# A change to a kernel

A Trainium2 kernel in raw Bass for eight cores. Each change is traced through the code before it is run; then its result is given, and at the end why.

## The inputs

From the reference program:

~~~python
kernel_name = 'mk_seq_preln_d1_jaxref_1024_ae75c6'
def setup_inputs(seed: int = 0):
    np.random.seed(seed)
    _w = jnp.asarray
    def _L0_attn_setup():
        import jax, jax.numpy as jnp
        import numpy as np
        N_HEADS = 16
        SCALE = 8.0
        key = jax.random.key(seed)
        k1, k2, k3, k4 = jax.random.split(key, 4)
        b, n, d_model, inner = (8, 2048, 1024, 1024)
        x = jax.random.normal(k1, (b, n, d_model), dtype=jnp.float32)
        Wqkv = jax.random.normal(k2, (3 * inner, d_model), dtype=jnp.float32) * (1.0 / np.sqrt(d_model))
        Wproj = jax.random.normal(k3, (d_model, inner), dtype=jnp.float32) * (1.0 / np.sqrt(inner))
        bproj = jax.random.normal(k4, (d_model,), dtype=jnp.float32) * 0.01
        return {'x': x, 'Wqkv': Wqkv, 'Wproj': Wproj, 'bproj': bproj}
    _L0_attn_in = _L0_attn_setup()
    def _L0_ffn_setup():
        import jax, jax.numpy as jnp
        import numpy as np
        HIDDEN = 1024
        INNER = 4096
        def _weight_quant(w):
            scale = 1.0 / jnp.clip(jnp.mean(jnp.abs(w)), 1e-05)
            wq = jnp.clip(jnp.round(w * scale), -1.0, 1.0) / scale
            return w + jax.lax.stop_gradient(wq - w)
        def _act_quant(x):
            scale = 127.0 / jnp.clip(jnp.max(jnp.abs(x), axis=-1, keepdims=True), 1e-05)
            xq = jnp.clip(jnp.round(x * scale), -128.0, 127.0) / scale
            return x + jax.lax.stop_gradient(xq - x)
        def _bitlinear(x, w):
            return jnp.einsum('bsi,oi->bso', _act_quant(x), _weight_quant(w))
        key = jax.random.key(seed)
        k0, k1, k2, k3 = jax.random.split(key, 4)
        x = jax.random.normal(k0, (4, 2048, HIDDEN), dtype=jnp.float32)
        w_gate = jax.random.normal(k1, (INNER, HIDDEN), dtype=jnp.float32) / np.sqrt(HIDDEN)
        w_up = jax.random.normal(k2, (INNER, HIDDEN), dtype=jnp.float32) / np.sqrt(HIDDEN)
        w_down = jax.random.normal(k3, (HIDDEN, INNER), dtype=jnp.float32) / np.sqrt(INNER)
        return {'x': x, 'w_gate': w_gate, 'w_up': w_up, 'w_down': w_down}
    _L0_ffn_in = _L0_ffn_setup()
    _d = {
        "L0_attn_x": _L0_attn_in["x"],
        "L0_attn_Wqkv": _L0_attn_in["Wqkv"],
        "L0_attn_Wproj": _L0_attn_in["Wproj"],
        "L0_attn_bproj": _L0_attn_in["bproj"],
        "L0_ffn_w_gate": _L0_ffn_in["w_gate"],
        "L0_ffn_w_up": _L0_ffn_in["w_up"],
        "L0_ffn_w_down": _L0_ffn_in["w_down"],
    }
    _x0 = _d["L0_attn_x"]
    _d["L0_attn_x"] = jax.random.normal(jax.random.fold_in(jax.random.key(seed), 1), (32, 2048, 1024), dtype=_x0.dtype)
    del _x0
    return _d
~~~

## The kernel

This version passes the check below. Parts that the changes do not touch are left out, as marked.

~~~python
import numpy as np
import ml_dtypes
import concourse.bass as bass
import concourse.mybir as mybir
from concourse.bass_utils import run_bass_kernel_spmd
# ... lines 6 to 11 stand in the diff
MAGIC = float(np.float32(1.5 * 2.0 ** 23))
NEG = -30080.0
EPS = 1e-5
D = 1024
FI = 4096
TOK = 512
NSUB = 4
NGRP = TOK // 8
# ... lines 20 to 34 left out
def build_nc(nt):
    n_tok = nt * TOK
    nc = bass.Bass("TRN2", target_bir_lowering=False)
    x_h = nc.dram_tensor("x", [n_tok, D], F32, kind="ExternalInput").ap()
    wqkvT_h = nc.dram_tensor("wqkvT", [D, 3 * D], F32, kind="ExternalInput").ap()
    wprojT_h = nc.dram_tensor("wprojT", [D, D], F32, kind="ExternalInput").ap()
    bproj_h = nc.dram_tensor("bproj", [1, D], F32, kind="ExternalInput").ap()
    wgT_h = nc.dram_tensor("wgT", [D, FI], F32, kind="ExternalInput").ap()
    wuT_h = nc.dram_tensor("wuT", [D, FI], F32, kind="ExternalInput").ap()
# ... lines 44 to 53 stand in the diff
    mask_h = nc.inline_tensor(mask_np, name="c_mask_h").ap()
    onesr_h = nc.inline_tensor(ones_row_np, name="c_onesr_h").ap()
    onesc_h = nc.inline_tensor(ones_col_np, name="c_onesc_h").ap()
# ... lines 57 to 69 stand in the diff
    with ExitStack() as ctx:
        e = ctx.enter_context
        c_id = e(nc.sbuf_tensor("c_id", [128, 128], BF16))
        c_sw = e(nc.sbuf_tensor("c_sw", [128, 128], BF16))
        c_1r = e(nc.sbuf_tensor("c_1r", [1, 128], BF16))
        c_1c = e(nc.sbuf_tensor("c_1c", [128, 1], F32))
        c_1rf = e(nc.sbuf_tensor("c_1rf", [1, 128], F32))
        wsc = e(nc.sbuf_tensor("wsc", [128, 4], F32))
# ... lines 78 to 90 stand in the diff
            "t_qkv", "c_qkvev", "t_ksw", "v_ksw",
# ... lines 92 to 116 stand in the diff
        atsb0 = e(nc.sbuf_tensor("atsb0", [128, 512], BF16))
        v8sb0 = e(nc.sbuf_tensor("v8sb0", [128, 256], BF16))
        AB = (nc.sbuf_base + 31) // 32 * 32
        KB = 1024
        def at(name, shape, dtype, off):
# ... lines 122 to 128 stand in the diff
        x_sb = [at(f"x_sb{i}", [128, 4096], F32, 64 * KB + 16 * KB * i) for i in range(2)]
        xn_tm = at("xn_tm", [128, 4096], BF16, 96 * KB)
        xn_fm = at("xn_fm", [128, 4096], BF16, 104 * KB)
        attn_fm = at("attn_fm", [128, 4096], BF16, 112 * KB)
        qt = at("qt", [128, 4096], BF16, 120 * KB)
# ... lines 134 to 152 left out
        asb = [asb0, asb1, asb2, asb3]
        atsb = [atsb0, atsb1, atsb2, atsb3]
# ... lines 155 to 176 stand in the diff
            sync.dma_start(out=c_sw[:], in_=swap_h).then_inc(SM["s_wa"], 16)
            sync.dma_start(out=c_mask[:], in_=mask_h).then_inc(SM["s_wa"], 16)
            sync.dma_start(out=c_1r[:], in_=onesr_h).then_inc(SM["s_wa"], 16)
            sync.dma_start(out=c_1c[:], in_=onesc_h).then_inc(SM["s_wa"], 16)
            sync.dma_start(out=c_1rf[:], in_=onesrf_h).then_inc(SM["s_wa"], 16)
# ... lines 182 to 190 left out
            for j in range(NPC):
# ... lines 192 to 197 left out
                sync.dma_start(out=dstv, in_=psrc).then_inc(SM["s_st2a" if j % 2 == 0 else "s_st2b"], 16)
            for i in range(nt):
                if i >= 2:
                    sync.wait_ge(SM["v_pe"], 8 * (i - 1))
                src = x_h[i * TOK:(i + 1) * TOK, :].rearrange("(s p) d -> p s d", p=128)
                dst = x_sb[i % 2][:].rearrange("p (s d) -> p s d", s=NSUB)
# ... lines 204 to 240 stand in the diff
            g.dma_start(out=wprojT[:].rearrange("p (m f) -> p m f", m=8),
                        in_=wprojT_h.rearrange("(m p) f -> p m f", p=128)).then_inc(SM["s_wag"], 16)
            g.dma_start(out=bproj[:], in_=bproj_h).then_inc(SM["s_wag"], 16)
# ... lines 244 to 251 stand in the diff
                g.wait_ge(SM["v_pe"], 8 * (i + 1))
# ... lines 253 to 271 stand in the diff
            t.wait_ge(SM["s_wag"], 16 * 3)
            t.matmul(P[0][0:1, 0:NPC], c_1c[:], acc_sb[:], start=True, stop=True).then_inc(SM["t_sums"], 1)
            t.wait_ge(SM["v_scales"], 1)
            t.matmul(P[1][:, 0:3], c_1rf[0:1, :], sums_sb[0:1, 8:11], start=True, stop=True).then_inc(SM["g_bc"], 1)
            for i in range(nt):
                t.wait_ge(SM["c_xn"], i + 1)
                for b in range(8):
# ... lines 279 to 290 left out
                    for kk in range(4):
                        mc = q * 4 + kk
                        ins = t.matmul(P[[2, 3, 0, 1][b % 4]][:, kk * 128:(kk + 1) * 128],
# ... lines 294 to 299 left out
                for c in range(24):
                    if i * 24 + c >= 2:
                        t.wait_ge(SM["c_qkvev"], i * 24 + c - 1)
                    for m in range(8):
                        ins = t.matmul(P[2 + c % 2][:],
# ... lines 305 to 314 left out
                def t_at(bb):
                    ib = i * NBAT + bb
                    BA = P[6] if (bb % 2 == 0 or bb == NBAT - 1) else P[0]
# ... lines 318 to 367 left out
                for bb in range(NBAT):
                    ib = i * NBAT + bb
                    Sb = P[4 + bb % 2]
                    BV = P[7] if (bb % 2 == 0 or bb == NBAT - 1) else P[1]
# ... lines 372 to 376 left out
                    for g4 in range(4):
                        G = bb * 4 + g4
# ... lines 379 to 398 left out
                    for g4 in range(4):
                        G = bb * 4 + g4
# ... lines 401 to 403 left out
                        ins = t.matmul(BV[64:128, g4 * 64:(g4 + 1) * 64], vt[64:128, qs],
# ... lines 405 to 422 left out
                t_at(NBAT - 1)
                t_av(NBAT - 2)
# ... lines 425 to 506 stand in the diff
                sc.activation(lns[:, 24:28], lns[:, 20:24], AF.Sqrt).then_inc(SM["c_sq"], 1)
            c_sqrt(0)
            for i in range(nt):
                for b in range(8):
                    s2, q = b // 2, b % 2
                    sc.wait_ge(SM["t_xnT"], i * 8 + b + 1)
                    dst = xn_fm[:].rearrange("p (mc t) -> p mc t", mc=8)[
                        :, q * 4:(q + 1) * 4, s2 * 128:(s2 + 1) * 128]
                    srcv = P[[2, 3, 0, 1][b % 4]][:].rearrange("p (mc4 t) -> p mc4 t", mc4=4)
                    sc.copy(dst, srcv).then_inc(SM["c_xnfm"], 1)
                for c in range(24):
                    sc.wait_ge(SM["t_qkv"], i * 24 + c + 1)
                    src = P[2 + c % 2][:].rearrange("p (G tb) -> p G tb", G=NGRP)
                    if c < 8:
                        dst = qt[:].rearrange("p (G c3 tb) -> p G c3 tb", G=NGRP, c3=8)[:, :, c, :]
                        ins = sc.mul(dst, src, 0.125)
                    elif c < 16:
                        dst = kt[:].rearrange("p (G c3 tb) -> p G c3 tb", G=NGRP, c3=8)[:, :, c - 8, :]
                        ins = sc.copy(dst, src)
                    else:
                        dst = vt[:].rearrange("p (G c3 tb) -> p G c3 tb", G=NGRP, c3=8)[:, :, c - 16, :]
                        ins = sc.copy(dst, src)
# ... lines 529 to 531 left out
                def sc_atev(bb):
                    ib = i * NBAT + bb
                    BA = P[6] if (bb % 2 == 0 or bb == NBAT - 1) else P[0]
# ... lines 535 to 538 left out
                def sc_avev(bb):
                    ib = i * NBAT + bb
                    BV = P[7] if (bb % 2 == 0 or bb == NBAT - 1) else P[1]
                    sc.wait_ge(SM["t_AV"], ib + 1)
                    srcv = BV[:, 256:512].rearrange("p (g4 c8 tb) -> p g4 c8 tb", g4=4, c8=8)
                    dst = attn_fm[:].rearrange("p (c8 t) -> p c8 t", c8=8)[
                        :, :, bb * 32:(bb + 1) * 32].rearrange("p c8 (g4 tb) -> p g4 c8 tb", g4=4)
                    sc.copy(dst, srcv).then_inc(SM["c_AVev"], 1)
                for bb in range(NBAT):
                    ib = i * NBAT + bb
                    BV = P[7] if (bb % 2 == 0 or bb == NBAT - 1) else P[1]
# ... lines 550 to 554 left out
                    for g4 in range(4):
                        ins = sc.activation(esb[bb % 2][:, g4 * 128:(g4 + 1) * 128],
# ... lines 557 to 559 left out
                    ins.then_inc(SM["c_E"], 1)
                    sc.wait_ge(SM["t_V8"], ib + 1)
                    if ib >= 4:
                        sc.wait_ge(SM["t_AV"], ib - 3)
                    sc.copy(v8sb[bb % 4][:], BV[:, 0:256]).then_inc(SM["c_V8ev"], 1)
# ... lines 565 to 568 left out
                sc_atev(NBAT - 2)
                sc_avev(NBAT - 3)
# ... lines 571 to 617 stand in the diff
            STT = v.scalar_tensor_tensor
            v.wait_ge(SM["t_sums"], 1)
            v.tensor_copy(sums_sb[0:1, 0:NPC], P[0][0:1, 0:NPC])
# ... lines 621 to 625 left out
            TS(sums_sb[0:1, 51:53], sums_sb[0:1, 48:50], 1.0 / (D * FI), 1e-5, ALU.mult, ALU.max)
            TS(sums_sb[0:1, 53:54], sums_sb[0:1, 50:51], 1.0 / (FI * D), 1e-5, ALU.mult, ALU.max)
            v.drain()
            v.reciprocal(sums_sb[0:1, 8:11], sums_sb[0:1, 51:54]).then_inc(SM["v_scales"], 1)
# ... lines 630 to 635 stand in the diff
                if j >= 2:
                    v.wait_ge(SM[f"s_qo{j % 2}"], 16 * (j // 2))
                TS(qtmp[:, 0:w], stage[j % 2][:, 0:w], wsc[:, sw_col(j):sw_col(j) + 1],
                   MAGIC, ALU.mult, ALU.add).then_inc(SM["v_stg"], 1)
# ... lines 640 to 646 stand in the diff
                ro = 36 if i % 2 == 0 else 44
                v.wait_ge(SM[f"s_x{i % 2}"], 16 * (i // 2 + 1))
                for s2 in range(NSUB):
                    xs = xb[:, s2 * 1024:(s2 + 1) * 1024]
# ... lines 651 to 677 left out
                for s2 in range(NSUB):
                    ins = TS(xn_tm[:, s2 * 1024:(s2 + 1) * 1024],
# ... lines 680 to 685 left out
            for i in range(nt):
# ... lines 687 to 692 left out
                def v_s1(bb):
# ... lines 694 to 701 left out
                    v.reduce_max(lns[:, mx], s1f[bb % 2][:].rearrange("p (g c) -> p g c", g=4),
                                 axis=AX.X, negate=True).then_inc(SM["v_S2"], 1)
# ... lines 704 to 716 left out
                def v_pevac(s, pc):
# ... lines 718 to 724 left out
                    STT(xnew_sb[i % 2][:, s * 1024 + pc * 512: s * 1024 + (pc + 1) * 512],
                        (P[4 + pc] if s == 3 else P[2 + j % 2])[:], 1.0,
                        xb[:, s * 1024 + pc * 512: s * 1024 + (pc + 1) * 512],
                        ALU.mult, ALU.add).then_inc(SM["v_pe"], 1)
# ... lines 729 to 739 left out
                v_pevac(2, 0)
# ... lines 741 to 862 stand in the diff
        block.scalar(scalar_body)
# ... lines 864 to 900 left out
    nt = per_core // TOK
# ... lines 902 to 912 left out
~~~

## The check

Each version is built for the chip and then run in the instruction-level simulator with its race detector on. The run must end, and the outputs must be finite and agree with the reference within bounds. A version can fail by a data race, a semaphore race, a deadlock, NaN or inf, wrong values, a read of memory that it has not written, or a refusal by the build. The simulator fills memory that was never written with NaN and refuses most reads of bytes that still belong to an earlier tile. The race detector takes semaphore waits and drains, with what follows from them, as order. Queue order serves between TensorE's matmuls and transposes, except in the row-tile case below; on another engine it does not order a compute instruction's write after an earlier compute instruction's read, whatever the distance. It also counts as data races, when nothing orders them, two engines on one PSUM bank and 32-partition quadrant, reads included; two matmuls from different row tiles of one tiling mode into one bank and quadrant; and two Pool instructions in which different Q7 cores both read or both write the same 16 partitions, the cores being counted from each operand's start partition. A wait on an engine's compute instruction covers its earlier compute instructions. Most reads of SBUF or PSUM bytes last written under another tensor's name are refused, padding included.

## Change 1, to the kernel above

~~~diff
--- before.py
+++ after.py
@@ -6,6 +6,7 @@
 from contextlib import ExitStack
 F32 = mybir.dt.float32
 BF16 = mybir.dt.bfloat16
+FP8 = mybir.dt.float8e4
 ALU = mybir.AluOpType
 AF = mybir.ActivationFunctionType
 AX = mybir.AxisListType
@@ -44,10 +45,10 @@
     wdT_h = nc.dram_tensor("wdT", [FI, D], F32, kind="ExternalInput").ap()
     out_h = nc.dram_tensor("out", [n_tok, D], F32, kind="ExternalOutput").ap()
     xnew_h = nc.dram_tensor("xnew_scr", [n_tok, D], F32).ap()
-    hq_h = nc.dram_tensor("hq_scr", [nt * NSUB, 128, FI], BF16).ap()
-    wgq_h = nc.dram_tensor("wgq_scr", [D, FI], BF16).ap()
-    wuq_h = nc.dram_tensor("wuq_scr", [D, FI], BF16).ap()
-    wdq_h = nc.dram_tensor("wdq_scr", [FI, D], BF16).ap()
+    wgq_h = nc.dram_tensor("wgq_scr", [8, 128, FI], FP8).ap()
+    wuq_h = nc.dram_tensor("wuq_scr", [8, 128, FI], FP8).ap()
+    wdq_h = nc.dram_tensor("wdq_scr", [128, 32 * D], FP8).ap()
+    ntot = nt * NSUB
     ident_np, swap_np, mask_np, ones_row_np, ones_col_np = _consts()
     ident_h = nc.inline_tensor(ident_np, name="c_ident_h").ap()
     swap_h = nc.inline_tensor(swap_np, name="c_swap_h").ap()
@@ -57,13 +58,13 @@
     onesrf_h = nc.inline_tensor(np.ones((1, 128), dtype=np.float32), name="c_onesrf_h").ap()
     def piece_desc(j):
         if j < 8:
-            return wgT_h[j * 128:(j + 1) * 128, :], wgq_h[j * 128:(j + 1) * 128, :], FI
+            return wgT_h[j * 128:(j + 1) * 128, :], wgq_h[:, :, j * 512:(j + 1) * 512].rearrange("c p f -> p c f"), FI
         if j < 16:
             k = j - 8
-            return wuT_h[k * 128:(k + 1) * 128, :], wuq_h[k * 128:(k + 1) * 128, :], FI
+            return wuT_h[k * 128:(k + 1) * 128, :], wuq_h[:, :, k * 512:(k + 1) * 512].rearrange("c p f -> p c f"), FI
         k = j - 16
         src = wdT_h[k * 512:(k + 1) * 512, :].rearrange("(s p) f -> p s f", p=128)
-        dst = wdq_h[k * 512:(k + 1) * 512, :].rearrange("(s p) f -> p s f", p=128)
+        dst = wdq_h[:, k * 4096:(k + 1) * 4096]
         return src, dst, FI
     def sw_col(j):
         return 0 if j < 8 else (1 if j < 16 else 2)
@@ -78,13 +79,15 @@
         sums_sb = e(nc.sbuf_tensor("sums_sb", [1, 64], F32))
         acc_sb = e(nc.sbuf_tensor("acc_sb", [128, NPC], F32))
         gam = e(nc.sbuf_tensor("gam", [128, 64], F32))
-        agm = e(nc.sbuf_tensor("agm", [128, 8], F32))
+        agm = e(nc.sbuf_tensor("agm", [128, 4], F32))
+        wm127 = e(nc.sbuf_tensor("wm127", [128, 4], F32))
         lns = e(nc.sbuf_tensor("lns", [128, 72], F32))
         ln2 = e(nc.sbuf_tensor("ln2", [128, 96], F32))
         P = [e(nc.psum_tensor(f"pb{i}", [128, 512], F32)) for i in range(8)]
         sem_names = [
-            "s_wa", "s_wag", "s_stg0", "s_stg1", "s_st2a", "s_st2b", "s_qo0", "s_qo1", "s_x0", "s_x1", "s_wb1", "s_wb2",
-            "s_xno0", "s_xno1", "s_xni0", "s_xni1", "s_xni2", "s_hqo0", "s_hqo1", "s_hqia", "s_hqib", "s_xnia", "s_xnib",
+            "s_wa", "s_wag", "s_stg0", "s_stg1", "s_st2a", "s_st2b", "s_qo0", "s_qo1", "s_x0", "s_x1",
+            "s_xno0", "s_xno1", *[f"s_wg{c}" for c in range(8)], *[f"s_wu{c}" for c in range(8)],
+            *[f"s_wd{c}" for c in range(4)], *[f"s_xb{c}" for c in range(5)],
             "s_out0", "s_out1", "g_bc",
             "c_abs", "t_sums", "v_scales", "v_stg", "v_q",
             "v_st1", "c_sq", "v_ln", "c_xn", "t_xnT", "c_xnfm",
@@ -92,25 +95,11 @@
             "t_S", "v_S2", "c_E", "v_A",
             "t_At", "c_Atev", "t_V8", "c_V8ev", "t_AV", "c_AVev",
             "t_pj", "v_pe",
-            "v_st2", "c_sq2", "v_xq", "t_xqT", "c_xqfm",
-            "t_g", "c_g", "t_u", "c_u", "v_M", "v_hq", "t_hqT", "c_hqfm",
+            "v_st2", "g_rs", "v_xq", "t_xqT", "a_xq",
+            "t_g", "a_silu", "t_u", "v_m", "v_hq", "t_hqT", "a_hq",
             "t_d", "v_o",
         ]
         SM = {n: e(nc.semaphore(n)) for n in sem_names}
-        DU = {}
-        def dmax(eng, out, in_, semname):
-            ins = eng.dma_start(out=out, in_=in_).then_inc(SM[semname], 16)
-            tot = 0
-            for u in ins.ins.sync.on_update:
-                if u.id == SM[semname].num:
-                    tot += u.update_value
-            if semname in DU:
-                assert DU[semname] == tot, (semname, DU[semname], tot)
-            else:
-                DU[semname] = tot
-            return ins
-        def du(semname):
-            return DU[semname]
         s1f0 = e(nc.sbuf_tensor("s1f0", [128, 512], F32))
         esb0 = e(nc.sbuf_tensor("esb0", [128, 512], F32))
         asb0 = e(nc.sbuf_tensor("asb0", [128, 512], BF16))
@@ -122,7 +111,7 @@
             assert AB + off + _bytes(shape, dtype) <= 229344, (name, off)
             return nc.alloc_sbuf_tensor_at(name, shape, dtype, offset=AB + off)
         def _bytes(shape, dtype):
-            esz = 4 if dtype == F32 else 2
+            esz = {F32: 4, BF16: 2, FP8: 1}[dtype]
             return shape[1] * esz
         wqkvT = at("wqkvT_sb", [128, 8 * 3072], BF16, 0)
         wprojT = at("wprojT_sb", [128, 8 * 1024], BF16, 48 * KB)
@@ -155,22 +144,21 @@
         v8sb = [v8sb0, v8sb1, v8sb2, v8sb3]
         stage = [at(f"stage{i}", [128, FI], F32, 120 * KB + 16 * KB * i) for i in range(2)]
         qtmp = at("qtmp", [128, FI], F32, 152 * KB)
-        qout = [at(f"qout{i}", [128, FI], BF16, 168 * KB + 8 * KB * i) for i in range(2)]
-        wgq = at("wgq_sb", [128, 8 * FI], BF16, 0)
-        wuq = at("wuq_sb", [128, 8 * FI], BF16, 64 * KB)
-        xnsub = [at(f"xnsub{i}", [128, 1024], F32, 128 * KB + 4 * KB * i) for i in range(2)]
-        xqm = at("xqm", [128, 1024], F32, 136 * KB)
-        xq_tm = [at(f"xq_tm{i}", [128, 1024], BF16, 140 * KB + 2 * KB * i) for i in range(3)]
-        xq_fm = [at(f"xq_fm{i}", [128, 1024], BF16, 146 * KB + 2 * KB * i) for i in range(2)]
-        silug = [at(f"silug{i}", [128, 512], F32, 150 * KB + 2 * KB * i) for i in range(2)]
-        u_sb = [at(f"u_sb{i}", [128, 512], F32, 154 * KB + 2 * KB * i) for i in range(2)]
-        m_sb = at("m_sb", [128, FI], F32, 158 * KB)
-        hq_tm = at("hq_tm", [128, FI], BF16, 174 * KB)
-        hq_fm = [at(f"hq_fm{i}", [128, FI], BF16, 182 * KB + 8 * KB * i) for i in range(2)]
-        wdq = at("wdq_sb", [128, 32 * 1024], BF16, 0)
-        hq_in = [at(f"hq_in{i}", [128, FI], BF16, 64 * KB + 8 * KB * i) for i in range(2)]
-        xnsub2 = [at(f"xnsub2{i}", [128, 1024], F32, 80 * KB + 4 * KB * i) for i in range(2)]
-        out_sb = [at(f"out_sb{i}", [128, 1024], F32, 88 * KB + 4 * KB * i) for i in range(2)]
+        qjunk = at("qjunk", [128, FI], BF16, 168 * KB)
+        qout = [at(f"qout{i}", [128, FI], FP8, 168 * KB + 4 * KB * i) for i in range(2)]
+        wg_sb = [at(f"wg{c}", [128, FI], FP8, 4 * KB * c) for c in range(8)]
+        wu_sb = [at(f"wu{c}", [128, FI], FP8, 32 * KB + 4 * KB * c) for c in range(8)]
+        wd_sb = [at(f"wd{c}", [128, 8 * D], FP8, 64 * KB + 8 * KB * c) for c in range(4)]
+        m_sb = [at(f"m{i}", [128, FI], F32, 96 * KB + 16 * KB * i) for i in range(2)]
+        hq_tm = at("hq_tm", [128, FI], BF16, 128 * KB)
+        hq_fm = [at(f"hq_fm{i}", [128, FI], BF16, 136 * KB + 8 * KB * i) for i in range(2)]
+        silug = [at(f"silug{i}", [128, 512], F32, 152 * KB + 2 * KB * i) for i in range(2)]
+        xq_tm = [at(f"xq_tm{i}", [128, D], BF16, 156 * KB + 2 * KB * i) for i in range(2)]
+        xq_fm = [at(f"xq_fm{i}", [128, D], BF16, 160 * KB + 2 * KB * i) for i in range(2)]
+        xnb = [at(f"xnb{i}", [128, D], F32, 164 * KB + 4 * KB * i) for i in range(5)]
+        outb = [at(f"outb{i}", [128, D], F32, 184 * KB + 4 * KB * i) for i in range(2)]
+        xc = at("xc", [128, D], F32, 192 * KB)
+        PG, PU, PD, PT = [P[0], P[1]], [P[2], P[3]], [P[4], P[5]], [P[6], P[7]]
         block = e(nc.Block())
         def sync_body(sync):
             sync.dma_start(out=c_id[:], in_=ident_h).then_inc(SM["s_wa"], 16)
@@ -204,37 +192,35 @@
                 sync.dma_start(out=dst, in_=src).then_inc(SM[f"s_x{i % 2}"], 16)
             sync.wait_ge(SM["s_qo0"], 16 * (NPC // 2))
             sync.wait_ge(SM["s_qo1"], 16 * (NPC // 2))
+            sync.wait_ge(SM["t_qkv"], 24 * nt)
+            sync.wait_ge(SM["c_qkvev"], 24 * nt)
+            for c in range(2):
+                sync.dma_start(out=wg_sb[c][:], in_=wgq_h[c]).then_inc(SM[f"s_wg{c}"], 16)
             sync.wait_ge(SM["v_pe"], 8 * nt)
-            sync.wait_ge(SM["c_AVev"], 16 * nt)
             sync.wait_ge(SM["s_xno0"], 16 * ((nt + 1) // 2))
             sync.wait_ge(SM["s_xno1"], 16 * (nt // 2))
-            sync.dma_start(out=wgq[:].rearrange("p (m f) -> p m f", m=8),
-                           in_=wgq_h.rearrange("(m p) f -> p m f", p=128)).then_inc(SM["s_wb1"], 16)
-            sync.dma_start(out=wuq[:].rearrange("p (m f) -> p m f", m=8),
-                           in_=wuq_h.rearrange("(m p) f -> p m f", p=128)).then_inc(SM["s_wb1"], 16)
-            for i in range(nt):
-                for s in range(NSUB):
-                    k = i * NSUB + s
-                    if k >= 2:
-                        sync.wait_ge(SM["v_xq"], k - 1)
-                    sync.wait_ge(SM[f"s_xno{i % 2}"], 16 * (i // 2 + 1))
-                    src = xnew_h[i * TOK + s * 128: i * TOK + (s + 1) * 128, :]
-                    sync.dma_start(out=xnsub[k % 2][:], in_=src).then_inc(SM[f"s_xni{k % 2}"], 16)
-            sync.wait_ge(SM["s_hqo0"], 16 * (nt * NSUB // 2))
-            sync.wait_ge(SM["s_hqo1"], 16 * (nt * NSUB // 2))
-            sync.dma_start(out=wdq[:].rearrange("p (m f) -> p m f", m=32),
-                           in_=wdq_h.rearrange("(m p) f -> p m f", p=128)).then_inc(SM["s_wb2"], 16)
-            for i in range(nt):
-                for s in range(NSUB):
-                    k = i * NSUB + s
-                    if k >= 2:
-                        sync.wait_ge(SM["v_o"], 2 * (k - 1))
-                    src = xnew_h[i * TOK + s * 128: i * TOK + (s + 1) * 128, :]
-                    sync.dma_start(out=xnsub2[k % 2][:], in_=src).then_inc(SM["s_xnia" if k % 2 == 0 else "s_xnib"], 16)
-                    if k >= 2:
-                        sync.wait_ge(SM["t_d"], 2 * (k - 1))
-                    sync.wait_ge(SM[f"s_hqo{k % 2}"], 16 * (k // 2 + 1))
-                    sync.dma_start(out=hq_in[k % 2][:], in_=hq_h[k, :, :]).then_inc(SM["s_hqia" if k % 2 == 0 else "s_hqib"], 16)
+            def load_xn(k):
+                if k >= 5:
+                    sync.wait_ge(SM["v_o"], 2 * (k - 4))
+                sync.dma_start(out=xnb[k % 5][:], in_=xnew_h[k * 128:(k + 1) * 128, :]).then_inc(SM[f"s_xb{k % 5}"], 16)
+            load_xn(0)
+            for c in range(8):
+                if c >= 2:
+                    sync.dma_start(out=wg_sb[c][:], in_=wgq_h[c]).then_inc(SM[f"s_wg{c}"], 16)
+                sync.dma_start(out=wu_sb[c][:], in_=wuq_h[c]).then_inc(SM[f"s_wu{c}"], 16)
+            for k in range(1, min(3, ntot)):
+                load_xn(k)
+            for c in range(4):
+                sync.dma_start(out=wd_sb[c][:], in_=wdq_h[:, c * 8192:(c + 1) * 8192]).then_inc(SM[f"s_wd{c}"], 16)
+            for k in range(ntot + 2):
+                if k + 3 < ntot:
+                    load_xn(k + 3)
+                if k >= 2:
+                    kd = k - 2
+                    sync.wait_ge(SM["v_o"], 2 * (kd + 1))
+                    sync.dma_start(out=out_h[kd * 128:(kd + 1) * 128, :], in_=outb[kd % 2][:]).then_inc(SM[f"s_out{kd % 2}"], 16)
+            sync.wait_ge(SM["s_out0"], 16 * ((ntot + 1) // 2))
+            sync.wait_ge(SM["s_out1"], 16 * (ntot // 2))
         def gpsimd_body(g):
             g.dma_start(out=wqkvT[:].rearrange("p (m f) -> p m f", m=8),
                         in_=wqkvT_h.rearrange("(m p) f -> p m f", p=128)).then_inc(SM["s_wag"], 16)
@@ -244,8 +230,8 @@
             for j in range(NPC):
                 psrc, pdst, w = piece_desc(j)
                 outv = qout[j % 2][:, 0:w]
-                if j >= 16:
-                    outv = outv.rearrange("p (s f) -> p s f", s=4)
+                if j < 16:
+                    outv = outv.rearrange("p (c f) -> p c f", c=8)
                 g.wait_ge(SM["v_q"], j + 1)
                 g.dma_start(out=pdst, in_=outv).then_inc(SM[f"s_qo{j % 2}"], 16)
             for i in range(nt):
@@ -253,19 +239,11 @@
                 dst = xnew_h[i * TOK:(i + 1) * TOK, :].rearrange("(s p) d -> p s d", p=128)
                 srcv = xnew_sb[i % 2][:].rearrange("p (s d) -> p s d", s=NSUB)
                 g.dma_start(out=dst, in_=srcv).then_inc(SM[f"s_xno{i % 2}"], 16)
-            for i in range(nt):
-                for s in range(NSUB):
-                    k = i * NSUB + s
-                    g.wait_ge(SM["c_hqfm"], 8 * (k + 1))
-                    g.dma_start(out=hq_h[k, :, :], in_=hq_fm[k % 2][:]).then_inc(SM[f"s_hqo{k % 2}"], 16)
-            for i in range(nt):
-                for s in range(NSUB):
-                    k = i * NSUB + s
-                    g.wait_ge(SM["v_o"], 2 * (k + 1))
-                    dst = out_h[i * TOK + s * 128: i * TOK + (s + 1) * 128, :]
-                    g.dma_start(out=dst, in_=out_sb[k % 2][:]).then_inc(SM[f"s_out{k % 2}"], 16)
-            g.wait_ge(SM["s_out0"], 16 * (nt * NSUB // 2))
-            g.wait_ge(SM["s_out1"], 16 * (nt * NSUB // 2))
+            for k in range(ntot):
+                L = 48 * (k % 2)
+                g.wait_ge(SM["v_st2"], k + 1)
+                g.tensor_scalar(ln2[:, L + 3:L + 4], ln2[:, L + 1:L + 2], EPS, -0.5,
+                                ALU.add, ALU.pow).then_inc(SM["g_rs"], 1)
         def tensor_body(t):
             t.wait_ge(SM["c_abs"], NPC)
             t.wait_ge(SM["s_wa"], 16 * 6)
@@ -425,82 +403,89 @@
                 t_av(NBAT - 1)
                 t_proj(3, 0)
                 t_proj(3, 1)
-            t.wait_ge(SM["s_wb1"], 32)
-            ntot_t = nt * NSUB
-            def xqT(k):
+            def xqT(k, b):
                 t.wait_ge(SM["v_xq"], k + 1)
-                for b in range(2):
-                    if k >= 2:
-                        t.wait_ge(SM["c_hqfm"], 8 * (k - 1))
-                    for kk in range(4):
-                        j = b * 4 + kk
-                        ins = t.matmul(P[6 + b][:, kk * 128:(kk + 1) * 128],
-                                       xq_tm[k % 3][:, j * 128:(j + 1) * 128], c_id[:],
-                                       start=True, stop=True)
-                    ins.then_inc(SM["t_xqT"], 1)
-            xqT(0)
-            def hqT(k, b):
-                t.wait_ge(SM["v_hq"], 2 * k + (1 if b < 4 else 2))
-                if b < 2 and k + 1 < ntot_t:
-                    t.wait_ge(SM["c_xqfm"], 2 * (k + 1) + 1 + b)
-                elif k * 8 + b >= 2:
-                    t.wait_ge(SM["c_hqfm"], k * 8 + b - 1)
+                if k >= 2:
+                    t.wait_ge(SM["a_hq"], 8 * (k - 2) + 7 + b)
+                elif k == 1:
+                    t.wait_ge(SM["a_xq"], b + 1)
                 for kk in range(4):
                     j = b * 4 + kk
-                    ins = t.matmul(P[6 + b % 2][:, kk * 128:(kk + 1) * 128],
-                                   hq_tm[:, j * 128:(j + 1) * 128], c_id[:],
-                                   start=True, stop=True)
+                    ins = t.matmul(PT[b][:, kk * 128:(kk + 1) * 128],
+                                   xq_tm[k % 2][:, j * 128:(j + 1) * 128], c_id[:], start=True, stop=True)
+                ins.then_inc(SM["t_xqT"], 1)
+            def hqT(k, b):
+                t.wait_ge(SM["v_hq"], 4 * k + b // 2 + 1)
+                if b >= 2:
+                    t.wait_ge(SM["a_hq"], 8 * k + b - 1)
+                elif k + 1 < ntot:
+                    t.wait_ge(SM["a_xq"], 2 * (k + 1) + b + 1)
+                else:
+                    t.wait_ge(SM["a_hq"], 8 * (k - 1) + 7 + b)
+                for kk in range(4):
+                    j = b * 4 + kk
+                    ins = t.matmul(PT[b % 2][:, kk * 128:(kk + 1) * 128],
+                                   hq_tm[:, j * 128:(j + 1) * 128], c_id[:], start=True, stop=True)
                 ins.then_inc(SM["t_hqT"], 1)
-            for i in range(nt):
-                for s in range(NSUB):
-                    k = i * NSUB + s
-                    t.wait_ge(SM["c_xqfm"], 2 * (k + 1))
-                    for pc in range(8):
-                        jg = k * 8 + pc
-                        if jg >= 3:
-                            t.wait_ge(SM["c_g"], jg - 2)
-                        for m in range(8):
-                            ins = t.matmul(P[[2, 3, 0][jg % 3]][:],
-                                           xq_fm[k % 2][:, m * 128:(m + 1) * 128],
-                                           wgq[:, m * FI + pc * 512: m * FI + (pc + 1) * 512],
-                                           start=(m == 0), stop=(m == 7))
-                        ins.then_inc(SM["t_g"], 1)
-                        if jg >= 3:
-                            t.wait_ge(SM["c_u"], jg - 2)
-                        for m in range(8):
-                            ins = t.matmul(P[[4, 5, 1][jg % 3]][:],
-                                           xq_fm[k % 2][:, m * 128:(m + 1) * 128],
-                                           wuq[:, m * FI + pc * 512: m * FI + (pc + 1) * 512],
-                                           start=(m == 0), stop=(m == 7))
-                        ins.then_inc(SM["t_u"], 1)
-                        if k >= 1:
-                            hqT(k - 1, pc)
-                    if k + 1 < ntot_t:
-                        xqT(k + 1)
-            for b in range(8):
-                hqT(ntot_t - 1, b)
-            t.wait_ge(SM["s_wb2"], 16)
-            for i in range(nt):
-                for s in range(NSUB):
-                    k = i * NSUB + s
-                    t.wait_ge(SM["s_hqia" if k % 2 == 0 else "s_hqib"], 16 * (k // 2 + 1))
-                    for pc in range(2):
-                        j = k * 2 + pc
-                        if j >= 4:
-                            t.wait_ge(SM["v_o"], j - 3)
-                        for m in range(32):
-                            ins = t.matmul(P[j % 4][:],
-                                           hq_in[k % 2][:, m * 128:(m + 1) * 128],
-                                           wdq[:, m * 1024 + pc * 512: m * 1024 + (pc + 1) * 512],
-                                           start=(m == 0), stop=(m == 31))
-                        ins.then_inc(SM["t_d"], 1)
+            def gate(k, pc):
+                jg = k * 8 + pc
+                if pc == 0:
+                    t.wait_ge(SM["a_xq"], 2 * (k + 1))
+                if k == 0:
+                    t.wait_ge(SM[f"s_wg{pc}"], 16)
+                if jg >= 2:
+                    t.wait_ge(SM["a_silu"], jg - 1)
+                for m in range(8):
+                    ins = t.matmul(PG[jg % 2][:], xq_fm[k % 2][:, m * 128:(m + 1) * 128],
+                                   wg_sb[pc][:, m * 512:(m + 1) * 512], start=(m == 0), stop=(m == 7))
+                ins.then_inc(SM["t_g"], 1)
+            def up(k, pc):
+                jg = k * 8 + pc
+                if k == 0:
+                    t.wait_ge(SM[f"s_wu{pc}"], 16)
+                if jg >= 2:
+                    t.wait_ge(SM["v_m"], jg - 1)
+                for m in range(8):
+                    ins = t.matmul(PU[jg % 2][:], xq_fm[k % 2][:, m * 128:(m + 1) * 128],
+                                   wu_sb[pc][:, m * 512:(m + 1) * 512], start=(m == 0), stop=(m == 7))
+                ins.then_inc(SM["t_u"], 1)
+            def down(k, pc):
+                pcd, q = pc // 4, pc % 4
+                if pc == 0:
+                    t.wait_ge(SM["a_hq"], 8 * (k + 1))
+                if k == 0:
+                    t.wait_ge(SM[f"s_wd{q}"], 16)
+                if q == 0 and k >= 1:
+                    t.wait_ge(SM["v_o"], 2 * (k - 1) + pcd + 1)
+                for m in range(8 * q, 8 * q + 8):
+                    ins = t.matmul(PD[pcd][:], hq_fm[k % 2][:, m * 128:(m + 1) * 128],
+                                   wd_sb[q][:, (m - 8 * q) * 1024 + pcd * 512:(m - 8 * q) * 1024 + (pcd + 1) * 512],
+                                   start=(m == 0), stop=(m == 31))
+                if q == 3:
+                    ins.then_inc(SM["t_d"], 1)
+            xqT(0, 0)
+            xqT(0, 1)
+            for k in range(ntot + 2):
+                for pc in range(8):
+                    if k < ntot:
+                        gate(k, pc)
+                    if pc == 7 and k + 1 < ntot:
+                        xqT(k + 1, 0)
+                        xqT(k + 1, 1)
+                    if k < ntot:
+                        up(k, pc)
+                    if 2 <= k:
+                        down(k - 2, pc)
+                    if 1 <= k <= ntot and 3 <= pc <= 6:
+                        hqT(k - 1, 2 * (pc - 3))
+                        hqT(k - 1, 2 * (pc - 3) + 1)
         def scalar_body(sc):
             for j in range(NPC):
                 _, _, w = piece_desc(j)
                 sc.wait_ge(SM[f"s_stg{j % 2}"], 16 * (j // 2 + 1))
                 if j > 0:
                     sc.drain()
-                sc.activation(qout[0][:, 0:w], stage[j % 2][:, 0:w], AF.Abs,
+                sc.activation(qjunk[:, 0:w], stage[j % 2][:, 0:w], AF.Abs,
                               accum_out=acc_sb[:, j:j + 1]).then_inc(SM["c_abs"], 1)
             def c_sqrt(i):
                 sc.wait_ge(SM["v_st1"], i + 1)
@@ -571,47 +556,37 @@
                 sc_atev(NBAT - 1)
                 sc_avev(NBAT - 2)
                 sc_avev(NBAT - 1)
-            ntot = nt * NSUB
-            def sq2(kq):
-                L = (kq % 2) * 48
-                sc.wait_ge(SM["v_st2"], kq + 1)
-                sc.activation(ln2[:, L + 3:L + 4], ln2[:, L + 2:L + 3], AF.Sqrt).then_inc(SM["c_sq2"], 1)
-            sq2(0)
-            if ntot > 1:
-                sq2(1)
-            def sc_hqev(kq, b):
-                sc.wait_ge(SM["t_hqT"], kq * 8 + b + 1)
-                if kq >= 2:
-                    sc.wait_ge(SM[f"s_hqo{kq % 2}"], 16 * (kq // 2))
-                sc.copy(hq_fm[kq % 2][:, b * 512:(b + 1) * 512],
-                        P[6 + b % 2][:]).then_inc(SM["c_hqfm"], 1)
-            def xq_evacs(k):
+            sc.wait_ge(SM["s_xno0"], 16 * ((nt + 1) // 2))
+            sc.wait_ge(SM["s_xno1"], 16 * (nt // 2))
+            def xq_ev(k, b):
+                sc.wait_ge(SM["t_xqT"], 2 * k + b + 1)
                 if k >= 2:
                     sc.wait_ge(SM["t_u"], 8 * (k - 1))
-                for b in range(2):
-                    sc.wait_ge(SM["t_xqT"], k * 2 + b + 1)
-                    sc.copy(xq_fm[k % 2][:, b * 512:(b + 1) * 512], P[6 + b][:]).then_inc(SM["c_xqfm"], 1)
-            xq_evacs(0)
-            for i in range(nt):
-                for s in range(NSUB):
-                    k = i * NSUB + s
-                    if k + 2 < ntot:
-                        sq2(k + 2)
-                    for pc in range(8):
-                        jg = k * 8 + pc
-                        sc.wait_ge(SM["t_g"], jg + 1)
-                        if jg >= 2:
-                            sc.wait_ge(SM["v_M"], jg - 1)
-                        sc.activation(silug[jg % 2][:], P[[2, 3, 0][jg % 3]][:], AF.Silu,
-                                      scale=agm[:, k % 4:k % 4 + 1]).then_inc(SM["c_g"], 1)
-                        sc.wait_ge(SM["t_u"], jg + 1)
-                        sc.copy(u_sb[jg % 2][:], P[[4, 5, 1][jg % 3]][:]).then_inc(SM["c_u"], 1)
-                        if k >= 1:
-                            sc_hqev(k - 1, pc)
-                    if k + 1 < ntot:
-                        xq_evacs(k + 1)
-            for b in range(8):
-                sc_hqev(ntot - 1, b)
+                sc.copy(xq_fm[k % 2][:, b * 512:(b + 1) * 512], PT[b][:]).then_inc(SM["a_xq"], 1)
+            def hq_ev(k, b):
+                sc.wait_ge(SM["t_hqT"], 8 * k + b + 1)
+                if k >= 2:
+                    sc.wait_ge(SM["t_d"], 2 * (k - 1))
+                sc.copy(hq_fm[k % 2][:, b * 512:(b + 1) * 512], PT[b % 2][:]).then_inc(SM["a_hq"], 1)
+            def silu(k, pc):
+                jg = k * 8 + pc
+                sc.wait_ge(SM["t_g"], jg + 1)
+                if jg >= 2:
+                    sc.wait_ge(SM["v_m"], jg - 1)
+                sc.activation(silug[jg % 2][:], PG[jg % 2][:], AF.Silu,
+                              scale=agm[:, 2 * (k % 2):2 * (k % 2) + 1]).then_inc(SM["a_silu"], 1)
+            xq_ev(0, 0)
+            xq_ev(0, 1)
+            for k in range(ntot + 1):
+                for pc in range(8):
+                    if 1 <= k and 4 <= pc <= 7:
+                        hq_ev(k - 1, 2 * (pc - 4))
+                        hq_ev(k - 1, 2 * (pc - 4) + 1)
+                    if k < ntot:
+                        silu(k, pc)
+                    if pc == 7 and k + 1 < ntot:
+                        xq_ev(k + 1, 0)
+                        xq_ev(k + 1, 1)
         def vector_body(v):
             TS = v.tensor_scalar
             TT = v.tensor_tensor
@@ -630,6 +605,9 @@
             v.wait_ge(SM["g_bc"], 1)
             v.tensor_copy(wsc[:, 0:3], P[1][:, 0:3])
             v.drain()
+            v.reciprocal(wm127[:, 0:3], wsc[:, 0:3])
+            v.drain()
+            TS(wm127[:, 0:2], wm127[:, 0:2], 1.0 / 127.0, None, ALU.mult)
             for j in range(NPC):
                 _, _, w = piece_desc(j)
                 v.wait_ge(SM["s_st2a" if j % 2 == 0 else "s_st2b"], 16 * (j // 2 + 1))
@@ -640,7 +618,7 @@
                 v.drain()
                 TS(qtmp[:, 0:w], qtmp[:, 0:w], MAGIC, None, ALU.subtract)
                 v.drain()
-                TS(qout[j % 2][:, 0:w], qtmp[:, 0:w], -1.0, 1.0, ALU.max, ALU.min).then_inc(SM["v_q"], 1)
+                TS(qout[j % 2][:, 0:w], qtmp[:, 0:w], -1.0, 1.0, ALU.max, ALU.min, saturate=False).then_inc(SM["v_q"], 1)
                 v.drain()
             def v_ln(i):
                 xb = x_sb[i % 2]
@@ -741,122 +719,88 @@
                 v_pevac(2, 1)
                 v_pevac(3, 0)
                 v_pevac(3, 1)
-            ntot = nt * NSUB
-            def b1_stats(k):
-                L = (k % 2) * 48
-                xs = xnsub[k % 2]
-                v.wait_ge(SM[f"s_xni{k % 2}"], 16 * (k // 2 + 1))
-                if k >= 2:
-                    v.wait_ge(SM["c_sq2"], k - 1)
-                v.drain()
+            def ln_stats(k):
+                L = 48 * (k % 2)
+                xs = xnb[k % 5]
+                v.wait_ge(SM[f"s_xb{k % 5}"], 16 * (k // 5 + 1))
                 v.bn_stats(ln2[:, L + 20:L + 26], xs[:, 0:512])
                 v.bn_stats(ln2[:, L + 26:L + 32], xs[:, 512:1024])
                 v.drain()
-                v.bn_aggr(ln2[:, L + 0:L + 2], ln2[:, L + 20:L + 32])
-                v.drain()
-                TS(ln2[:, L + 2:L + 3], ln2[:, L + 1:L + 2], EPS, None, ALU.add)
-                v.reduce_max(ln2[:, L + 7:L + 8], xs[:], axis=AX.X)
-                v.tensor_reduce(ln2[:, L + 8:L + 9], xs[:], AX.X, ALU.min).then_inc(SM["v_st2"], 1)
-            def b1_rest(k):
-                L = (k % 2) * 48
-                xs = xnsub[k % 2]
-                v.wait_ge(SM["c_sq2"], k + 1)
-                v.reciprocal(ln2[:, L + 4:L + 5], ln2[:, L + 3:L + 4])
-                v.drain()
-                TT(ln2[:, L + 5:L + 6], ln2[:, L + 4:L + 5], ln2[:, L + 4:L + 5], ALU.mult)
-                v.drain()
-                TT(ln2[:, L + 18:L + 19], ln2[:, L + 5:L + 6], ln2[:, L + 2:L + 3], ALU.mult)
-                v.drain()
-                TS(ln2[:, L + 19:L + 20], ln2[:, L + 18:L + 19], -0.5, 1.5, ALU.mult, ALU.add)
-                v.drain()
-                TT(ln2[:, L + 6:L + 7], ln2[:, L + 4:L + 5], ln2[:, L + 19:L + 20], ALU.mult)
-                v.drain()
-                TT(ln2[:, L + 9:L + 10], ln2[:, L + 7:L + 8], ln2[:, L + 0:L + 1], ALU.subtract)
-                TT(ln2[:, L + 10:L + 11], ln2[:, L + 0:L + 1], ln2[:, L + 8:L + 9], ALU.subtract)
-                v.drain()
-                TT(ln2[:, L + 11:L + 12], ln2[:, L + 9:L + 10], ln2[:, L + 10:L + 11], ALU.max)
-                v.drain()
-                TT(ln2[:, L + 12:L + 13], ln2[:, L + 11:L + 12], ln2[:, L + 6:L + 7], ALU.mult)
-                v.drain()
-                TS(ln2[:, L + 13:L + 14], ln2[:, L + 12:L + 13], 1e-5, None, ALU.max)
-                v.drain()
-                v.reciprocal(ln2[:, L + 14:L + 15], ln2[:, L + 13:L + 14])
-                v.drain()
-                TS(ln2[:, L + 15:L + 16], ln2[:, L + 14:L + 15], 127.0, None, ALU.mult)
-                v.drain()
-                TT(ln2[:, L + 16:L + 17], ln2[:, L + 6:L + 7], ln2[:, L + 15:L + 16], ALU.mult)
-                v.drain()
-                STT(ln2[:, L + 17:L + 18], ln2[:, L + 0:L + 1], -1.0, ln2[:, L + 16:L + 17], ALU.mult, ALU.mult)
-                v.drain()
-                TS(ln2[:, L + 10:L + 11], ln2[:, L + 17:L + 18], 1.0, MAGIC, ALU.mult, ALU.add)
-                if k >= 4:
-                    v.wait_ge(SM["c_g"], 8 * (k - 3))
-                TT(ln2[:, L + 18:L + 19], ln2[:, L + 15:L + 16], wsc[:, 0:1], ALU.mult)
-                TT(ln2[:, L + 19:L + 20], ln2[:, L + 15:L + 16], wsc[:, 1:2], ALU.mult)
-                v.drain()
-                v.reciprocal(agm[:, k % 4:k % 4 + 1], ln2[:, L + 18:L + 19])
-                v.reciprocal(agm[:, 4 + k % 4:5 + k % 4], ln2[:, L + 19:L + 20])
-                if k >= 3:
-                    v.wait_ge(SM["t_xqT"], 2 * (k - 2))
-                TS(xqm[:], xs[:], ln2[:, L + 16:L + 17], ln2[:, L + 10:L + 11], ALU.mult, ALU.add)
-                v.drain()
-                TS(xq_tm[k % 3][:], xqm[:], MAGIC, None, ALU.subtract).then_inc(SM["v_xq"], 1)
-            def b1_m(k):
-                L = (k % 2) * 48
-                for pc in range(8):
-                    jg = k * 8 + pc
-                    v.wait_ge(SM["c_u"], jg + 1)
-                    v.wait_ge(SM["c_g"], jg + 1)
-                    STT(m_sb[:, pc * 512:(pc + 1) * 512], u_sb[jg % 2][:],
-                        agm[:, 4 + k % 4:5 + k % 4], silug[jg % 2][:],
-                        ALU.mult, ALU.mult).then_inc(SM["v_M"], 1)
-                    v.drain()
-                    v.reduce_max(ln2[:, L + 32 + pc:L + 33 + pc],
-                                 m_sb[:, pc * 512:(pc + 1) * 512],
-                                 axis=AX.X, apply_absolute_value=True)
+                v.bn_aggr(ln2[:, L + 0:L + 2], ln2[:, L + 20:L + 32]).then_inc(SM["v_st2"], 1)
+                v.drain()
+                TS(xc[:], xs[:], ln2[:, L + 0:L + 1], None, ALU.subtract)
+            def act_quant(k):
+                L = 48 * (k % 2)
+                v.drain()
+                v.reduce_max(ln2[:, L + 4:L + 5], xc[:], axis=AX.X, apply_absolute_value=True)
+                v.wait_ge(SM["g_rs"], k + 1)
+                v.drain()
+                TT(ln2[:, L + 5:L + 6], ln2[:, L + 4:L + 5], ln2[:, L + 3:L + 4], ALU.mult)
+                v.drain()
+                TS(ln2[:, L + 6:L + 7], ln2[:, L + 5:L + 6], 1e-5, None, ALU.max)
+                v.drain()
+                v.reciprocal(ln2[:, L + 7:L + 8], ln2[:, L + 6:L + 7])
+                TS(agm[:, 2 * (k % 2):2 * (k % 2) + 2], wm127[:, 0:2], ln2[:, L + 6:L + 7], None, ALU.mult)
+                v.drain()
+                TS(ln2[:, L + 8:L + 9], ln2[:, L + 7:L + 8], 127.0, ln2[:, L + 3:L + 4], ALU.mult, ALU.mult)
+                v.drain()
+                TS(xc[:], xc[:], ln2[:, L + 8:L + 9], MAGIC, ALU.mult, ALU.add)
+                if k >= 2:
+                    v.wait_ge(SM["t_xqT"], 2 * (k - 1))
+                v.drain()
+                TS(xq_tm[k % 2][:], xc[:], MAGIC, None, ALU.subtract).then_inc(SM["v_xq"], 1)
+            def h_mul(k, pc):
+                jg = k * 8 + pc
+                L = 48 * (k % 2)
+                v.wait_ge(SM["t_u"], jg + 1)
+                v.wait_ge(SM["a_silu"], jg + 1)
+                ms = m_sb[k % 2][:, pc * 512:(pc + 1) * 512]
+                STT(ms, PU[jg % 2][:], agm[:, 2 * (k % 2) + 1:2 * (k % 2) + 2], silug[jg % 2][:],
+                    ALU.mult, ALU.mult).then_inc(SM["v_m"], 1)
+                v.drain()
+                v.reduce_max(ln2[:, L + 32 + pc:L + 33 + pc], ms, axis=AX.X, apply_absolute_value=True)
+            def h_scale(k):
+                L = 48 * (k % 2)
                 v.drain()
                 v.reduce_max(ln2[:, L + 40:L + 41], ln2[:, L + 32:L + 40], axis=AX.X)
                 v.drain()
-                TS(ln2[:, L + 41:L + 42], ln2[:, L + 40:L + 41], 1e-5, None, ALU.max)
+                TS(ln2[:, L + 41:L + 42], ln2[:, L + 40:L + 41], 1e-5, 1.0 / 127.0, ALU.max, ALU.mult)
                 v.drain()
                 v.reciprocal(ln2[:, L + 42:L + 43], ln2[:, L + 41:L + 42])
-                v.drain()
-                TS(ln2[:, L + 43:L + 44], ln2[:, L + 42:L + 43], 127.0, None, ALU.mult)
-                v.drain()
-                TT(ln2[:, L + 44:L + 45], ln2[:, L + 43:L + 44], wsc[:, 2:3], ALU.mult)
-                v.drain()
-                v.reciprocal(gam[:, k:k + 1], ln2[:, L + 44:L + 45])
+                TT(gam[:, k:k + 1], ln2[:, L + 41:L + 42], wm127[:, 2:3], ALU.mult)
+                v.drain()
+            def h_quant(k, q):
+                L = 48 * (k % 2)
+                ms = m_sb[k % 2][:, q * 1024:(q + 1) * 1024]
+                TS(ms, ms, ln2[:, L + 42:L + 43], MAGIC, ALU.mult, ALU.add)
                 if k >= 1:
                     v.wait_ge(SM["t_hqT"], 8 * k)
-                for hh in range(2):
-                    hs = slice(hh * 2048, (hh + 1) * 2048)
-                    TS(m_sb[:, hs], m_sb[:, hs], ln2[:, L + 43:L + 44], MAGIC, ALU.mult, ALU.add)
-                    v.drain()
-                    TS(hq_tm[:, hs], m_sb[:, hs], MAGIC, None, ALU.subtract).then_inc(SM["v_hq"], 1)
-                    v.drain()
-            b1_stats(0)
-            b1_rest(0)
-            if ntot > 1:
-                b1_stats(1)
-                b1_rest(1)
-            for k in range(ntot):
-                if k + 2 < ntot:
-                    b1_stats(k + 2)
-                    b1_rest(k + 2)
-                b1_m(k)
-            for i in range(nt):
-                for s in range(NSUB):
-                    k = i * NSUB + s
-                    v.wait_ge(SM["s_xnia" if k % 2 == 0 else "s_xnib"], 16 * (k // 2 + 1))
-                    for pc in range(2):
-                        j = k * 2 + pc
-                        v.wait_ge(SM["t_d"], j + 1)
-                        if k >= 2 and pc == 0:
-                            v.wait_ge(SM[f"s_out{k % 2}"], 16 * (k // 2))
-                        STT(out_sb[k % 2][:, pc * 512:(pc + 1) * 512],
-                            P[j % 4][:], gam[:, k:k + 1],
-                            xnsub2[k % 2][:, pc * 512:(pc + 1) * 512],
-                            ALU.mult, ALU.add).then_inc(SM["v_o"], 1)
+                v.drain()
+                TS(hq_tm[:, q * 1024:(q + 1) * 1024], ms, MAGIC, None, ALU.subtract).then_inc(SM["v_hq"], 1)
+            def out_ev(k, pcd):
+                v.wait_ge(SM["t_d"], 2 * k + pcd + 1)
+                if k >= 2 and pcd == 0:
+                    v.wait_ge(SM[f"s_out{k % 2}"], 16 * (k // 2))
+                STT(outb[k % 2][:, pcd * 512:(pcd + 1) * 512], PD[pcd][:], gam[:, k:k + 1],
+                    xnb[k % 5][:, pcd * 512:(pcd + 1) * 512], ALU.mult, ALU.add).then_inc(SM["v_o"], 1)
+            ln_stats(0)
+            act_quant(0)
+            for k in range(ntot + 3):
+                for pc in range(8):
+                    if pc == 0 and k >= 3:
+                        out_ev(k - 3, 1)
+                    if 1 <= k <= ntot and pc <= 3:
+                        h_quant(k - 1, pc)
+                    if pc == 4 and k + 1 < ntot:
+                        ln_stats(k + 1)
+                    if pc == 5 and k + 1 < ntot:
+                        act_quant(k + 1)
+                    if k < ntot:
+                        h_mul(k, pc)
+                    if pc == 4 and 2 <= k <= ntot + 1:
+                        out_ev(k - 2, 0)
+                if k < ntot:
+                    h_scale(k)
         block.sync(sync_body)
         block.gpsimd(gpsimd_body)
         block.tensor(tensor_body)
~~~

### Trace

1. The diff, in order.
 - An `FP8` alias.
 - DRAM scratch for the weights becomes FP8 in chunked layouts; `hq_scr` goes.
 - `piece_desc` has new destinations.
 - `agm` shrinks to 4 columns and `wm127` is new. Semaphores are renamed; `dmax`/`du` go.
 - The SBUF map for the second half is new, with `qjunk` and `PG/PU/PD/PT`.
 - Sync: early `wg` loads, a five-slot `xnb` ring, output stores.
 - Gpsimd: a reshape of `outv` and a `pow` per subtile.
 - Tensor: gate, up, down and transposes fused.
 - Scalar: `qjunk`, new evacuations.
 - Vector: `wm127`, FP8 quantised output, new statistics and pipeline.

2. Layout of the weights. Gate piece j holds rows 128j..128j+127; `outv` as (c=8, f=512) goes to `wgq_h[c, p, j*512+f]`. Chunk c then has block m=j at m*512, which `wg_sb[pc][:, m*512:(m+1)*512]` reads. Down piece k has s=0..3 at k*4096+s*1024, so block m=4k+s sits at m*1024; `wd_sb[q]` takes m=8q..8q+7 at (m-8q)*1024. Piece 23 ends at column 32768, the tensor's end. The indices agree. Values -1, 0, 1 are exact in FP8, and DMA source and destination dtypes match, so there is no cast. The moving operand is FP8 and the stationary BF16; the Trainium skill does not say whether they may differ. The acceptance of that and of `saturate=False` stays a small open risk.

3. Space. The highest address of the new second-half map is `xc`, 192+4=196 KiB; the old second-half map ended at 198 KiB. `agm` loses 16 bytes and `wm127` adds 16. `qjunk` at 168..176 KiB covers both `qout`; Scalar's writes are ordered before Vector's by `c_abs`, then `t_sums`. `qout` is rewritten under its own name before the store.

4. Do early loads hit live bytes? `wg_sb[0..1]` are 0..8 KiB, inside `wqkvT`, whose readers end at `t_qkv` 24*nt, waited. The rest follow `v_pe` 8*nt and both `s_xno`. Weight scratch reads follow both `s_qo`. Vector enters the new map through `s_xb0`, issued after those waits, so `xc` and `xq_tm` inherit them. Scalar waits both `s_xno` itself before `xq_fm` and `silug`. Tensor's first new PSUM write waits `v_xq` 1, after all old evacuations by Vector. The removed `c_AVev` wait: the projection consumes `attn_fm`; its own wait is in left-out lines, so nothing rests against it here.

5. Scales. `wsc` is 1/mean, so `wm127` columns 0,1 become mean/127 and column 2 mean. `agm = wm127 * max(amax*rstd,1e-5)` is the right dequantisation factor. L+8 is 127/max(amax*rstd,1e-5)*rstd. L+41 is max(hmax,1e-5)/127, its reciprocal the quantiser, `gam` that times mean. With 8192 tokens per core, nt=16 and ntot=64, `gam` fits exactly.

6. Pool's `pow`. It waits `v_st2` k+1, carried by `bn_aggr`, reads L+1, writes L+3. Could L+3 of k-2 still be in use? `bn_aggr(k)` comes after `act_quant(k-2)` on Vector, with drains, and the wait covers earlier instructions. `bn_aggr(k)` overwriting L+1 comes after `g_rs` k-1. Operands are SBUF fp32, one Pool core per partition group, so no cross-core overlap arises.

7. Vector without drains. `ln_stats` drains before `bn_aggr` and before `xc`. In `act_quant` each dependent pair has a drain; `agm` and the reciprocal both read L+6 after one. The last read of `xc` is followed by the drain in `h_mul` before the next `ln_stats`. `agm` parity reuse: writing (k+1)%2 in trip k at pc 5 follows `a_silu` 8k from `h_mul(k-1,7)`. Scalar's read of `agm` follows `t_g`, `a_xq`, `t_xqT`, `v_xq`. `h_quant` rereads `ms` after a drain, and `hq_tm` reuse waits `t_hqT` 8k. `m_sb` alternates and its readers drained a trip before. These close.

8. Transposes in P[6], P[7]. k=0: `xqT(1,b)` waits `a_xq` b+1. k=1: `hqT(0,0)` waits `a_xq` 3, the evacuation of `xqT(1,0)`; `hqT(0,2)` waits `a_hq` 1; `xqT(2,0)` waits `a_hq` 7, which is b=6 of subtile 0. Last, k=64: `hqT(63,0)` waits `a_hq` 8*62+7=503, the evacuation of `hqT(62,6)`. All name the previous user of the bank.

9. Gate and up. jg=2 waits `a_silu` 1 and `v_m` 1, the readers of jg=0. `silug[jg%2]` waits `v_m` jg-1. `xq_fm(k)` waits `t_u` 8(k-1), the last up of k-2. The STT takes one PSUM tensor input, as the Trainium skill's "PSUM — Partial Sum Buffer" requires.

10. Down. Its group in `PD[pcd]` spans four pc trips, interleaved with groups in other banks. That skill page says the first matmul clears its own bank only, so partial sums survive. `down(k,0)` waits `a_hq` 8(k+1); PD[0] waits `v_o` 2(k-1)+1, PD[1] 2(k-1)+2. `hq_ev(k)` waits `t_d` 2(k-1), the end of down(k-2).

11. Can a cycle form? Tensor trip k pc 3 needs `v_hq` 4(k-1)+1, given by Vector at pc 0. Pc 4 needs `a_hq` 8(k-1)+1, from Scalar pc 4, which needs only Tensor pc 3. Pc 7 `xqT(k+1)` needs `v_xq` k+2, from Vector pc 5, before `h_mul(k,5)`; that in turn needs up(k,5) and `silu(k,5)`. It also needs `a_hq` 8(k-1)+7, from Scalar pc 7 before `silu(k,7)`. `down(k-2,4)` needs `out_ev(k-3,1)`, Vector pc 0 of the same trip. `out_ev(k-2,0)` after `h_mul(k,4)` needs down(k-2,3), Tensor pc 3. No cycle.

12. Sync ring. load 5 at trip 2 waits `v_o` 2, the last read of slot 0. Output 0 waits the same value. `out_ev(2,0)` in Vector trip 4 waits `s_out0` 16, already issuable after trip 3. At the end, `out_ev(63,1)` is at k=66, inside range(67), and Sync's k=65 stores 63 after `v_o` 128. Final waits are 16*32 on each parity. Each slot's semaphore has one DMA in flight.

13. Weighing: no fault was found in order, banks, counts or arithmetic. The riskiest new access is `PT` shared by both transposes, closed by `a_xq` 2(k+1)+b+1 and `a_hq` 8(k-2)+7+b. What remains is a build refusal over FP8 beside BF16 or the `saturate` argument. A pass is forecast.

Verdict before the run: it passes the check (chance of passing: 82 in 100).

### Result

The version was refused by the build.

~~~text
AssertionError: tensor_scalar on nc.gpsimd: op0=add and op1=pow must each be one of bypass, add, subtract, mult, max, min, is_equal, is_gt, is_ge, is_le, is_lt, the Pool engine's TENSOR_SCALAR op set (neuron-cc: NCC_IXCG966 "Instruction engine check failed (Pool)"; a bit-vector op pair is a Vector-engine-only form there, NCC_IBIR766). not_equal and the bit-vector ops run on nc.vector.tensor_scalar; divide, pow, mod and abs_max on neither engine's tensor_scalar
  line 846, in kernel: nc = build_nc(nt)
  line 805, in build_nc: block.gpsimd(gpsimd_body)
  line 245, in gpsimd_body: g.tensor_scalar(ln2[:, L + 3:L + 4], ln2[:, L + 1:L + 2], EPS, -0.5,
~~~

## Trying a fix

The build stopped at line 245, called from line 805: change 1's `g.tensor_scalar` on `ln2` has `op0=add`, `op1=pow`. The message lists the Pool set without `pow` and says that neither engine's `tensor_scalar` takes it, so step 6 checked the order of an unbuildable instruction. Moving the line to Vector would not help. A repair must supply 1/sqrt(var + EPS) in L+3 before `act_quant` uses it. Pool can still add EPS. Scalar takes the `Sqrt`, as in the passing version, and Vector the reciprocal. Scalar's wait must stand after `silu(k, 4)` and before `silu(k, 6)`: the latter needs `h_mul(k, 4)`, while `h_mul(k, 5)` follows `act_quant(k + 1)`. No other printed instruction uses `pow`.

~~~diff
--- before.py
+++ after.py
@@ -96,5 +96,5 @@
             "t_At", "c_Atev", "t_V8", "c_V8ev", "t_AV", "c_AVev",
             "t_pj", "v_pe",
-            "v_st2", "g_rs", "v_xq", "t_xqT", "a_xq",
+            "v_st2", "g_rs", "a_rs", "v_xq", "t_xqT", "a_xq",
             "t_g", "a_silu", "t_u", "v_m", "v_hq", "t_hqT", "a_hq",
             "t_d", "v_o",
@@ -243,6 +243,6 @@
                 L = 48 * (k % 2)
                 g.wait_ge(SM["v_st2"], k + 1)
-                g.tensor_scalar(ln2[:, L + 3:L + 4], ln2[:, L + 1:L + 2], EPS, -0.5,
-                                ALU.add, ALU.pow).then_inc(SM["g_rs"], 1)
+                g.tensor_scalar(ln2[:, L + 2:L + 3], ln2[:, L + 1:L + 2], 1.0, EPS,
+                                ALU.mult, ALU.add).then_inc(SM["g_rs"], 1)
         def tensor_body(t):
             t.wait_ge(SM["c_abs"], NPC)
@@ -576,4 +576,9 @@
                 sc.activation(silug[jg % 2][:], PG[jg % 2][:], AF.Silu,
                               scale=agm[:, 2 * (k % 2):2 * (k % 2) + 1]).then_inc(SM["a_silu"], 1)
+            def rs_sqrt(k):
+                L = 48 * (k % 2)
+                sc.wait_ge(SM["g_rs"], k + 1)
+                sc.activation(ln2[:, L + 9:L + 10], ln2[:, L + 2:L + 3], AF.Sqrt).then_inc(SM["a_rs"], 1)
+            rs_sqrt(0)
             xq_ev(0, 0)
             xq_ev(0, 1)
@@ -585,4 +590,6 @@
                     if k < ntot:
                         silu(k, pc)
+                    if pc == 4 and k + 1 < ntot:
+                        rs_sqrt(k + 1)
                     if pc == 7 and k + 1 < ntot:
                         xq_ev(k + 1, 0)
@@ -734,5 +741,6 @@
                 v.drain()
                 v.reduce_max(ln2[:, L + 4:L + 5], xc[:], axis=AX.X, apply_absolute_value=True)
-                v.wait_ge(SM["g_rs"], k + 1)
+                v.wait_ge(SM["a_rs"], k + 1)
+                v.reciprocal(ln2[:, L + 3:L + 4], ln2[:, L + 9:L + 10])
                 v.drain()
                 TT(ln2[:, L + 5:L + 6], ln2[:, L + 4:L + 5], ln2[:, L + 3:L + 4], ALU.mult)
~~~

Pool now uses only `mult` and `add`. `v_st2`, `g_rs` and `a_rs` chain the three engines, and the existing drain follows the reciprocal. Columns L+2 and L+9 are otherwise unused in the new half; their reuse follows `bn_aggr(k)`, after `act_quant(k - 2)`. Scalar's new wait needs Vector only up to `ln_stats(k + 1)`, so no cycle forms. The main risk is a refusal in the bodies not yet built: FP8 beside BF16, or `saturate=False`. A pass remains likelier. Chance of passing: 74 in 100.

The patched version passed the check.

The run confirms the patch in the simulator, not on a chip; it does not test the hunks singly. The patch cures the fault for the check, giving up Pool's one-instruction root: Scalar is back in the chain. No other place needs mending. "after `silu(k, 4)` and before `silu(k, 6)`" is too narrow: after `silu(k, 3)` and before `silu(k, 7)`, which waits for `h_mul(k, 5)`, would do.

## Why change 1 failed

The rule comes from the build's own assertion: every op of a `tensor_scalar` must belong to the set of the engine that runs it, whatever its operands, waits and memory. Before the change, these lines kept to it: Vector added `EPS`, Scalar took `AF.Sqrt`, and Vector's reciprocal and refinement used only `mult` and `add`. The refusal came while the body was being traced, before any program existed.

On a chip. The build refuses this version, so no program exists and nothing reaches a chip.

The trace in hindsight. Step 6 went wrong. It took "Pool's `pow`" and checked slots, waits and core overlap, then closed on "Operands are SBUF fp32". It never asked whether `ALU.pow` is an allowed op of `tensor_scalar` on Pool. The diff shows it in the only Pool compute instruction that the change adds, where the removed lines reached the same value by another route. That novelty could have marked the line as a risk; the build's rule decides it.

Steps 2 and 13 placed the build risk on FP8 beside BF16 and on `saturate=False`. The patched version keeps both and passes, so neither is refused. Step 13 named the right kind of failure, a build refusal, but the wrong lines.

To carry over. When a change moves a computation to another engine or fuses two ops into one `tensor_scalar`, check each op against what that engine accepts in that instruction form, apart from operands, memory and waits; `pow` is refused in `tensor_scalar`.
